# A change to a kernel

A Trainium2 kernel in raw Bass. Each change is traced through the code before it is run; then its result is given, and at the end why.

## The inputs

The reference program's inputs, by name, type and shape:

~~~text
x: float32 [8, 512, 256]
ctx_768: float32 [8, 1024, 192]
L0_xattn_w_q: float32 [256, 1024]
L0_xattn_w_kv: float32 [192, 2048]
L0_xattn_w_out: float32 [1024, 256]
L0_xattn_b_out: float32 [256]
L0_ffn_Wr: float32 [256, 8]
L0_ffn_br: float32 [8]
L0_ffn_W1: float32 [8, 256, 256]
L0_ffn_b1: float32 [8, 256]
L0_ffn_W2: float32 [8, 256, 256]
L0_ffn_b2: float32 [8, 256]
L1_xattn_q_w: float32 [256, 256]
L1_xattn_q_b: float32 [256]
L1_xattn_k_w: float32 [256, 192]
L1_xattn_k_b: float32 [256]
L1_xattn_v_w: float32 [256, 192]
L1_xattn_v_b: float32 [256]
L1_xattn_o_w: float32 [256, 256]
L1_xattn_o_b: float32 [256]
L1_ffn_W_in: float32 [256, 1024]
L1_ffn_b_in: float32 [1024]
L1_ffn_W_out: float32 [1024, 256]
L1_ffn_b_out: float32 [256]
~~~

## The kernel

This version passes the check below. Parts that the changes do not touch are left out, as marked.

~~~python
from contextlib import ExitStack
import concourse.bass as bass
from concourse import mybir
F32 = mybir.dt.float32
F32R = mybir.dt.float32r
I32 = mybir.dt.int32
U32 = mybir.dt.uint32
ALU = mybir.AluOpType
ACT = mybir.ActivationFunctionType
AX = mybir.AxisListType
P = 128
B, NQ, D = 8, 512, 256
NK, DC = 1024, 192
DC1 = DC - P
QT = NQ // P
KT = NK // P
DCH = D // P
# ... lines 18 to 21 left out
MS = 4 * QT
RING = 4
NE = 8
FT = D // P
H1, HD1 = 16, 16
NG, GH = 4, 4
QD = 32
# ... lines 29 to 49 left out
    for qt in range(QT):
# ... lines 51 to 53 left out
    for qt in range(QT):
# ... lines 55 to 59 left out
    for qt in range(QT):
# ... lines 61 to 65 left out
def first_attention(nc, ident, ident_r, ones, mhalf, d, wk_parts, ctx_parts, x_next):
    with ExitStack() as ctx:
        def sb(name, shape, dt=F32):
            return ctx.enter_context(nc.sbuf_tensor("a0_" + name, shape, dt))
        def psum(name, shape):
            return ctx.enter_context(nc.psum_tensor("a0_" + name, shape, F32))
        def sem(name):
            return ctx.enter_context(nc.semaphore("a0_" + name))
# ... lines 74 to 79 left out
        wv = sb("wv", [P, 4, H0 * HD0], F32R)
        wq = sb("wq", [P, 2, DCH, P])
# ... lines 82 to 89 left out
        xnT = sb("xnT", [P, DCH, NQ])
# ... lines 91 to 96 left out
        prob = sb("prob", [P, RING, 2, NQ])
# ... lines 98 to 104 left out
        qz = sb("qz", [P, 2, NQ], F32R)
        mhalves = sb("mhalves", [P, QT, 2, 2])
        mcol = sb("mcol", [P, QT, HD0 + 2], F32R)
        ps_t = [psum(f"t{i}", [P, 2, NQ]) for i in range(2)]
        ps_m = psum("m", [P, 2, 512])
        ps_o = psum("o", [P, NQ])
        ps_x = psum("x", [P, NQ])
# ... lines 112 to 114 left out
        s_raw = sem("raw_weights")
        s_wh = sem("weights_high")
        s_wl = sem("weights_low")
# ... lines 118 to 124 left out
        s_const = sem("const")
        s_ctx = sem("ctx_loaded")
# ... lines 127 to 132 left out
        s_xnT = sem("xnT_ready")
        s_vps = sem("v_projected")
        s_va = sem("v_kept_by_act")
        s_vd = sem("v_kept_by_dve")
        s_kq = sem("kq_projected")
        s_hi = sem("kq_split_hi")
        s_lo = sem("kq_split_lo")
# ... lines 140 to 161 left out
        raw_v = oT[:, 0:4, :].rearrange("p (c a) n -> p c (a n)", c=2)
# ... lines 163 to 168 left out
        block = ctx.enter_context(nc.Block())
        @block.sync
        def _(sp):
# ... lines 172 to 185 left out
            def stack(nx, loading=None):
                u = nx.set
                heads = (slice(0, HD0), slice(HD0, P))
                def move(dst, src):
                    sp.dma_start(dst.bitcast(F32), src.bitcast(F32)).then_inc(s_stk, 16)
                if not (isinstance(nx.g, int) and nx.g < 2):
                    sp.wait_ge(s_qk, KT * nx.g - KT)
                elif loading is not None:
                    sp.wait_ge(s_kq, 3 * loading.g - 3)
                if loading is not None:
                    load_w(loading, loading.p)
                sp.wait_ge(s_hi, 3 * nx.g + 2)
                for hd in range(2):
                    move(q_hl[heads[0], u, hd, :], qz[heads[hd], hd, :])
                    move(q_hm[heads[0], u, hd, :], qz[heads[hd], hd, :])
                sp.wait_ge(s_lo, 3 * nx.g + 2)
                for hd in range(2):
                    move(q_hl[heads[1], u, hd, :], ql_n[heads[hd], :])
                sp.wait_ge(s_hi, 3 * nx.g + 3)
                for hd in range(2):
                    move(k_hh[heads[0], u, hd, :], kh_n[heads[hd], :])
                    move(k_hh[heads[1], u, hd, :], kh_n[heads[hd], :])
                sp.wait_ge(s_lo, 3 * nx.g + 3)
                for hd in range(2):
                    move(k_lm[heads[0], u, hd, :], kl_n[heads[hd], :])
# ... lines 211 to 277 left out
        def _(pe):
            def turn_queries(b):
                pe.wait_ge(s_ln, 14 * (b + 1))
                for c in range(DCH):
                    for qt in range(QT):
                        mm = pe.transpose(ps_m[:, c, qt * P:(qt + 1) * P], xn[:, qt, c * P:(c + 1) * P],
                                          ident[:])
                mm.then_inc(s_tr, 1)
            def project_k(pr):
                u = pr.set
                for n in range(2):
                    keys = slice(n * 512, (n + 1) * 512)
# ... lines 290 to 320 left out
            def scores(pr, t, among=None):
                u = pr.set
                keys = slice(t * P, (t + 1) * P)
# ... lines 324 to 357 left out
            def attend(pr, nx, nn, turned=None):
                todo = [(nx, c) for c in range(MS)] if nx is not None else []
                def maxima(count):
                    for _ in range(min(count, len(todo))):
                        max_scores(*todo.pop(0))
# ... lines 363 to 400 left out
            def project_v(b, t):
                if t >= 2:
                    pe.wait_ge(s_va if t % 2 == 0 else s_vd, KT // 2 * b + t // 2)
                for n in range(2):
                    cols = slice(n * 512, (n + 1) * 512)
# ... lines 406 to 441 left out
            first = pair(0, 0)
# ... lines 443 to 461 left out
        def _(act):
# ... lines 463 to 471 left out
            def split_high_q(nx):
# ... lines 473 to 475 left out
                for hd in range(2):
                    rows = slice(hd * HD0, (hd + 1) * HD0)
# ... lines 478 to 486 left out
            def split_context_high(b, c):
                act.wait_ge(s_ctx, 32 * (b + 1))
# ... lines 489 to 493 left out
            def attend(pr, nx, nn, turned=None):
                for t in range(KT):
                    exps(pr, t)
                    if turned is not None and t in (4, 6):
                        if t == 4:
                            act.wait_ge(s_kq, 3 * NP * turned)
# ... lines 500 to 509 left out
            def keep_turned(b):
                act.wait_ge(s_tr, b + 1)
                nc.scalar.copy(xnT[:], ps_m[:]).then_inc(s_xnT, 1)
            def keep_v(b, t):
                act.wait_ge(s_vps, KT * b + t + 1)
# ... lines 515 to 539 left out
            act.wait_ge(s_raw, 64)
            for whole, high, second, _low in split_tasks():
                nc.scalar.copy(high, whole).then_inc(s_wh, 1)
                if second is not None:
                    nc.scalar.copy(second, whole).then_inc(s_wh, 1)
# ... lines 545 to 548 left out
            first = pair(0, 0)
# ... lines 550 to 561 left out
        def _(dve):
            rows = [x_in[:, qt, :] for qt in range(QT)]
            first_rows = [x_res[:, qt, :] for qt in range(QT)]
            def split_context_low(b, c):
                dve.wait_ge(s_ch, 2 * b + c + 1)
                if c == 0:
                    low, whole, high = ctx_low[:], ctx_raw[:, 0, :], ctx_high[:]
                else:
                    low, whole, high = ctx_tail[DC1:P, :], ctx_raw[0:DC1, 1, :], ctx_tail[0:DC1, :]
                nc.vector.tensor_tensor(low, whole, high, ALU.subtract).then_inc(s_cl, 1)
            def split_low(nx):
                for hd in range(2):
                    dve.wait_ge(s_hi, 3 * nx.g + 1 + hd)
                    rows = slice(hd * HD0, (hd + 1) * HD0)
                    nc.vector.tensor_tensor(ql_n[rows, :], ps_x[rows, :], qz[rows, hd, :],
                                            ALU.subtract).then_inc(s_lo, 1)
                dve.wait_ge(s_hi, 3 * nx.g + 3)
                nc.vector.tensor_tensor(kl_n[:], ps_m[:].rearrange("p a n -> p (a n)"), kh_n[:],
                                        ALU.subtract).then_inc(s_lo, 1)
# ... lines 581 to 585 left out
            def join_max(nx):
                dve.wait_ge(s_max, MS * (nx.g + 1))
                dve.wait_ge(s_mrow, nx.g)
                nc.vector.tensor_reduce(mcol[:, :, HD0:HD0 + 2], mhalves[:], AX.X, ALU.max).then_inc(s_mcol, 1)
            def invert(pr, qt):
# ... lines 591 to 593 left out
                cols = slice(qt * P, (qt + 1) * P)
                nc.vector.reciprocal(recip[:, cols], ps_x[:, cols]).then_inc(s_rec, 1)
# ... lines 596 to 618 left out
            def keep_v(b, t):
                dve.wait_ge(s_vps, KT * b + t + 1)
# ... lines 621 to 651 left out
            for n, (whole, high, _second, low) in enumerate(split_tasks()):
                dve.wait_ge(s_wh, n // 2 * 3 + n % 2 + 1)
                nc.vector.tensor_tensor(low, whole, high, ALU.subtract).then_inc(s_wl, 1)
            first = pair(0, 0)
# ... lines 656 to 668 left out
        def _(pool):
# ... lines 670 to 686 left out
            def add_probs(g):
                acc = prob_sum[:]
                for t in range(1, KT):
# ... lines 690 to 694 left out
                    nc.gpsimd.tensor_tensor(acc, prob[:, (t - 1) % RING] if t == 1 else acc,
                                            prob[:, t % RING], ALU.add).then_inc(s_acc, 1)
# ... lines 697 to 711 left out
            pool.wait_ge(s_const, 32)
# ... lines 713 to 715 left out
def experts(nc, x_sb, ident, mhalf, d, x_before):
    with ExitStack() as ctx:
        def sb(name, shape, dt=F32):
            return ctx.enter_context(nc.sbuf_tensor("e_" + name, shape, dt))
        def psum(name, shape):
            return ctx.enter_context(nc.psum_tensor("e_" + name, shape, F32))
        def sem(name):
            return ctx.enter_context(nc.semaphore("e_" + name))
# ... lines 724 to 741 left out
        xnT = sb("xnT", [P, DCH, B * NQ])
# ... lines 743 to 746 left out
        bias = sb("bias", [P, D])
# ... lines 748 to 751 left out
        s_const = sem("const")
# ... lines 753 to 764 left out
        s_xnT = sem("xnT_ready")
# ... lines 766 to 771 left out
        block = ctx.enter_context(nc.Block())
        @block.sync
        def _(sp):
# ... lines 775 to 777 left out
            sp.dma_start(wr[:], d["wr"].rearrange("(c k) n -> k c n", k=P)).then_inc(s_const, 16)
            sp.dma_start(br[:], d["br"]).then_inc(s_const, 16)
# ... lines 780 to 810 left out
        def _(pe):
# ... lines 812 to 816 left out
            pe.wait_ge(s_const, 32)
# ... lines 818 to 820 left out
            def turn_rows(b):
                pe.wait_ge(s_ln, 14 * (b + 1))
                pe.wait_ge(s_xnT, b)
# ... lines 824 to 827 left out
            def two_batches(i, last):
                for u in range(2):
                    b = 2 * i + u
                    pe.wait_ge(s_xnT, b + 1)
# ... lines 832 to 857 left out
        def _(act):
            def keep_turned(b):
                act.wait_ge(s_tr, b + 1)
                nc.scalar.copy(xnT[:, :, bass.ds(b * NQ, NQ)], ps_tr[:]).then_inc(s_xnT, 1)
            def two_batches(i, last):
                for u in range(2):
                    b = 2 * i + u
                    for n in range(4):
# ... lines 866 to 869 left out
                        nc.scalar.activation(hT[:, n // 2, n % 2, :], ps_h[:, n % 2, :], ACT.Gelu,
                                             bias=b1[:, u, n // 2, n % 2:n % 2 + 1]).then_inc(s_g, 1)
# ... lines 872 to 878 left out
        def _(dve):
# ... lines 880 to 891 left out
            dve.wait_ge(s_const, 32)
# ... lines 893 to 920 left out
        def _(pool):
# ... lines 922 to 926 left out
            def two_batches(i, last):
                for u in range(2):
# ... lines 929 to 934 left out
                    nc.gpsimd.tensor_tensor(bias[:], b2[:, u, 0, :], b2[:, u, 1, :], ALU.add).then_inc(s_bt, 1)
# ... lines 936 to 946 left out
def second_attention(nc, x_sb, ident, ident_r, mhalf, d, ctx_parts, x_dram, spare, s_win, s_xs):
    with ExitStack() as ctx:
        def sb(name, shape, dt=F32):
            return ctx.enter_context(nc.sbuf_tensor("a1_" + name, shape, dt))
        def psum(name, shape):
            return ctx.enter_context(nc.psum_tensor("a1_" + name, shape, F32))
        def sem(name):
            return ctx.enter_context(nc.semaphore("a1_" + name))
        RB = 3
        VW = HD1 + 2
# ... lines 957 to 967 stand in the diff
        stats = sb("stats", [P, QT, 6])
        mv = sb("mv", [P, QT, 2])
        veps = sb("veps", [P, QT])
        rstd = sb("rstd", [P, QT])
        xn = spare[:, 0:QT, :]
        xnT = spare[:, QT:2 * QT, :].rearrange("p (c a) f -> p c (a f)", c=DCH)
        v_all = sb("v_all", [P, KT, H1, VW])
        vh = sb("vh", [P, 2, NK], F32R)
        vl = sb("vl", [P, 2, NK], F32R)
        qh = sb("qh", [P, 2, NQ], F32R)
        ql = sb("ql", [P, 2, NQ], F32R)
        qz = sb("qz", [P, 2, GH, NQ], F32R)
        vs = sb("vs", [P, 2, GH, NK], F32R)
        qs = sb("qs", [P, 2, GH, NQ], F32R)
        prob = sb("prob", [P, RB, GH, NQ])
        o_rows = sb("o_rows", [P, JQ, QD])
        recip = sb("recip", [P, JQ])
        o_n = sb("o_n", [P, NG, D])
        oT = prob[:, 1, 0:2, :]
        mhalfs = sb("mhalves", [P, 2, QT, GH, 2])
        mcol = sb("mcol", [P, QT, 3 * QD + GH], F32R)
        ps_t = [psum(f"t{i}", [P, 2, NQ]) for i in range(2)]
        ps_m = psum("m", [P, 2, 512])
        ps_o = psum("o", [P, NQ])
        ps_x = psum("x", [P, NQ])
# ... lines 993 to 999 stand in the diff
        s_ln = sem("ln_steps")
        s_rstd = sem("rstd")
        s_bias = sem("bias_added")
        s_tr = sem("transposed")
        s_xnT = sem("xnT_ready")
        s_vps = sem("v_projected")
        s_vk = sem("v_kept")
        s_kq = sem("vq_projected")
        s_hi = sem("vq_split_hi")
        s_lo = sem("vq_split_lo")
        s_st = [sem("stacked0"), sem("stacked1")]
        s_qz = sem("queries_spread")
        s_oz = sem("o_zeroed")
        s_sel = sem("selectors")
        s_fill = sem("fills")
        s_mx = sem("max_scores")
        s_max = sem("max_taken")
# ... lines 1017 to 1025 left out
        s_otr = sem("o_transposed")
        s_ot = sem("oT_ready")
        s_out = sem("out_projected")
# ... lines 1029 to 1071 stand in the diff
                                 ctx_parts[bass.ds(b, 1), :, c, :].rearrange("a p k -> p (a k)")
# ... lines 1073 to 1108 stand in the diff
            batch(B - 1, 0)
        @block.tensor
        def _(pe):
            def turn_queries(b, c, bank=ps_x[:]):
                pe.wait_ge(s_ln, 14 * (b + 1))
# ... lines 1114 to 1144 stand in the diff
                for qt in range(QT):
                    mm = pe.matmul(ps_x[0:3 * QD + GH, qt * P:(qt + 1) * P], mcol[:, qt, :], ident_r[:],
                                   start=True, stop=True)
                mm.then_inc(s_mrow, 1)
            def scores(G, u, t, j):
                keys = slice(t * P, (t + 1) * P)
# ... lines 1151 to 1154 left out
                for h in range(2):
                    mm = pe.matmul(ps_t[j][:, h, :], vs[:, u, 2 * j + h, keys], qs[:, u, 2 * j + h, :],
                                   start=True, stop=True)
                mm.then_inc(s_qk, 1)
            def probs_v(G, n, t):
                pe.wait_ge(s_exp, 2 * KT * G + 2 * t + 2)
                for h in range(GH):
                    mm = pe.matmul(ps_o[QD * h:QD * h + VW, :], v_all[:, t, GH * n + h, :],
                                   prob[:, t % RB, h, :], start=(t == 0), stop=(t == KT - 1))
                mm.then_inc(s_pv, 1)
            def attend(b, n, left):
                G, u = NG * b + n, n % 2
                todo = list(range(CMB)) if n < NG - 1 or left else []
# ... lines 1168 to 1179 stand in the diff
                    scores(G, u, t, 1)
                    if t < KT - 1:
                        maxima(1)
                    if t == 1:
                        pe.wait_ge(s_oraw, G)
                    if t >= 1:
# ... lines 1186 to 1208 stand in the diff
                if t >= 4:
                    pe.wait_ge(s_vk, KT * b + t - 3)
                o = ps_t[t % 2][:, t // 2 % 2, 0:D]
                for step, (context, piece, rows) in enumerate(ctx_weights):
                    mm = pe.matmul(o, context[:, t * P:(t + 1) * P], wv[0:rows, piece, :],
                                   start=(step == 0), stop=(piece == 3))
                mm.then_inc(s_vps, 1)
            def turn_outputs(b):
                for n in range(NG):
                    pe.wait_ge(s_on, NG * b + n + 1)
                    for c in range(DCH):
                        mm = pe.transpose(ps_m[:, c, n * P:(n + 1) * P], o_n[:, n, c * P:(c + 1) * P], ident[:])
                mm.then_inc(s_otr, 1)
            def batch(b, left):
# ... lines 1223 to 1225 left out
                if left:
# ... lines 1227 to 1230 left out
                    pe.wait_ge(s_mkept, 2 * NG * (b + 1) + 2)
# ... lines 1232 to 1234 left out
                for qt in range(QT):
                    for c in range(DCH):
                        mm = pe.matmul(out_banks[qt][:, 0:D], oT[:, c, qt * P:(qt + 1) * P],
                                       wo[:, c, :], start=(c == 0), stop=(c == DCH - 1))
# ... lines 1239 to 1241 left out
            for c in range(DCH):
                turn_queries(0, c, first_banks[c])
            pe.wait_ge(s_ctx, 48)
            pe.wait_ge(s_wl, 2)
            pe.wait_ge(s_wh, 3)
            pe.wait_ge(s_fill, 1)
            for c in range(3):
                if c < DCH:
# ... lines 1250 to 1267 stand in the diff
            pe.wait_ge(s_oz, 1)
            for b in range(B - 2):
                batch(b, 2)
# ... lines 1271 to 1273 left out
        def _(act):
            def exps(G, t, j):
                act.wait_ge(s_qk, 2 * KT * G + 2 * t + j + 1)
# ... lines 1277 to 1288 stand in the diff
                               bank.rearrange("p (r j) -> p r j", j=JQ)).then_inc(s_xnT, 1)
            def keep_max_rows(G, u):
                act.wait_ge(s_mrow, G + 1)
                for j in range(2):
                    nc.scalar.copy(qs[3 * QD:3 * QD + GH, u, 2 * j:2 * j + 2, :],
                                   ps_x[3 * QD:3 * QD + GH, :].unsqueeze(1).to_broadcast([GH, 2, NQ])
# ... lines 1295 to 1310 stand in the diff
                for n in range(NG):
                    attend(b, n, left)
                act.wait_ge(s_otr, b + 1)
                nc.scalar.copy(oT[:], ps_m[:]).then_inc(s_ot, 1)
            tasks = list(split_tasks())
            def split_weights(which):
                for whole, high, second, _low in which:
                    nc.scalar.copy(high, whole).then_inc(s_wh, 1)
                    if second is not None:
                        nc.scalar.copy(second, whole).then_inc(s_wh, 1)
            def fill_selectors(u, h):
                nc.scalar.mul(vs[3 * QD:P, u, h, :],
# ... lines 1323 to 1343 stand in the diff
                batch(b, 2)
            batch(B - 2, 1)
            batch(B - 1, 0)
        @block.vector
# ... lines 1348 to 1359 stand in the diff
                dve.wait_ge(s_mx, CMB * G + c + 1)
                nc.vector.tensor_reduce(mhalfs[:, u, qt, h, k:k + 1], ps_m[:, k, :], AX.X, ALU.max
                                        ).then_inc(s_max, 1)
            def combine(G, u):
                dve.wait_ge(s_max, CMB * (G + 1))
                dve.wait_ge(s_mrow, G)
                nc.vector.tensor_tensor(mcol[:, :, 3 * QD:3 * QD + GH], mhalfs[:, u, :, :, 0], mhalfs[:, u, :, :, 1], ALU.max
# ... lines 1367 to 1371 left out
            def divide(G, n):
                dve.wait_ge(s_oraw, G + 1)
                nc.vector.reciprocal(recip[:], o_rows[:, :, HD1]).then_inc(s_rec, 1)
                dve.wait_ge(s_rec, G + 1)
                nc.vector.tensor_tensor(o_n[:, n, :].rearrange("p (j f) -> p j f", j=JQ), o_rows[:, :, 0:HD1],
                                        recip[:].unsqueeze(2).to_broadcast([P, JQ, HD1]), ALU.mult
# ... lines 1378 to 1394 stand in the diff
                    keep_o(G - 1)
                    divide(G - 1, n - 1)
            def keep_v(b, t):
                dve.wait_ge(s_vps, KT * b + t + 1)
                nc.vector.tensor_tensor(v_all[:, t, :, 0:HD1],
                                        ps_t[t % 2][:, t // 2 % 2, 0:D].rearrange("p (h f) -> p h f", h=H1),
                                        bv[:].rearrange("p (h f) -> p h f", h=H1), ALU.add).then_inc(s_vk, 1)
            def normalise_batch(b):
                normalise_rows(nc, dve, rows_of(b), stats, mv, veps, rstd, xn, s_ln, s_rstd, b, b + 1)
            def batch(b, left):
                for n in range(NG):
                    attend(b, n, left)
                keep_o(NG * b + NG - 1)
                divide(NG * b + NG - 1, NG - 1)
                if left:
                    for t in range(KT):
                        keep_v(b + 1, t)
                        if left == 2 and t == 3:
                            dve.wait_ge(s_tr, DCH * (b + 2))
# ... lines 1414 to 1419 left out
            def split_weights(which):
                for n in which:
                    whole, high, _second, low = tasks[n]
                    dve.wait_ge(s_wh, n // 2 * 3 + n % 2 + 1)
                    nc.vector.tensor_tensor(low, whole, high, ALU.subtract).then_inc(s_wl, 1)
            tasks = list(split_tasks())
# ... lines 1426 to 1441 stand in the diff
            normalise_batch(1)
            for b in range(B - 2):
                batch(b, 2)
            batch(B - 2, 1)
# ... lines 1446 to 1454 stand in the diff
                pool.wait_ge(s_ln, 14 * b + 10)
                nc.gpsimd.tensor_tensor(rstd[:], veps[:], mhalf[:, 0:QT], ALU.pow).then_inc(s_rstd, 1)
# ... lines 1457 to 1463 stand in the diff
            pool.wait_ge(s_fill, FILLS)
            pool.wait_ge(s_const, 16 * NCONST)
            def add_bias(b):
# ... lines 1467 to 1474 left out
def quantised_layer(nc, ident, ones, mhalf, d, x_dram, out, spare, s_win, s_xs):
    x_view = x_dram.rearrange("(t p) f -> p t f", p=P)
    out_view = out.rearrange("(t p) f -> p t f", p=P)
    with ExitStack() as ctx:
        def sb(name, shape, dt=F32, to=ctx):
            return to.enter_context(nc.sbuf_tensor("f_" + name, shape, dt))
# ... lines 1481 to 1499 left out
        def psum(name, shape, to=ctx):
            return to.enter_context(nc.psum_tensor("f_" + name, shape, F32))
        def sem(name):
            return ctx.enter_context(nc.semaphore("f_" + name))
# ... lines 1504 to 1519 left out
        def whole_amax(block, key, cols, steps, turned):
            part, row, low, every, scale, inv = amax[key]
            @block.tensor
            def _(pe):
# ... lines 1524 to 1526 left out
                pe.matmul(ps_a[:, P:P + 1], ones[0:1, :], low[:], start=True, stop=True).then_inc(turned, 1)
            @block.vector
            def _(dve):
                nc.vector.tensor_reduce(part[:], cols[:], AX.X, ALU.max).then_inc(steps, 1)
# ... lines 1531 to 1533 left out
                nc.vector.tensor_scalar(low[:], row[:], TINY, None, ALU.max).then_inc(steps, 1)
# ... lines 1535 to 1545 left out
        with ExitStack() as ab:
            win = sb("win", [P, DCH, FF], F32R, to=ab)
            xnT = sb("xnT", [P, DCH, B * NQ], to=ab)
            with ExitStack() as a:
# ... lines 1550 to 1567 left out
                s_xnT = sem("xnT_ready")
                with nc.Block() as block:
# ... lines 1570 to 1584 left out
                    def _(pe):
# ... lines 1586 to 1593 left out
                        with pe.Fori(0, B // 2) as i:
                            for u in range(2):
                                b = 2 * i + u
                                pe.wait_ge(s_xn, QT * (b + 1))
                                pe.wait_ge(s_xnT, b)
# ... lines 1599 to 1604 left out
                    def _(act):
# ... lines 1606 to 1608 left out
                        with act.Fori(0, B) as b:
                            act.wait_ge(s_tr, b + 1)
                            nc.scalar.copy(xnT[:, :, bass.ds(b * NQ, NQ)], ps_tr[:]).then_inc(s_xnT, 1)
# ... lines 1612 to 1660 left out
            with nc.Block() as block:
                @block.vector
                def _(dve):
                    def rounded(b):
                        cols = xnT[:, :, bass.ds(b * NQ, NQ)]
                        nc.vector.tensor_scalar(cols, cols, amax["x"][4][:], MAGIC, ALU.mult, ALU.add
                                                ).then_inc(s_xi, 1)
                    def low(b, u):
# ... lines 1669 to 1710 left out
                def _(act):
                    def high(b, u):
                        act.wait_ge(s_xi, b + 1)
                        nc.scalar.activation(x_high[:, u], xnT[:, :, bass.ds(b * NQ, NQ)], ACT.Identity,
                                             bias=minus_magic[:]).then_inc(s_xh, 1)
                    def gelus(b):
                        for ft in range(FFT):
                            act.wait_ge(s_h, FFT * b + ft + 1)
                            nc.scalar.activation(hid[:, ft, bass.ds(b * NQ, NQ)], ps_h[:, ft % 4, :], ACT.Gelu,
                                                 bias=bin_[:, ft:ft + 1], scale=h_scale[:, ft:ft + 1]
# ... lines 1721 to 1732 left out
        CT = 2
        CH = FFT // CT
        AHEAD = 3
# ... lines 1736 to 1749 left out
        s_st = [sem("out_stored0"), sem("out_stored1")]
        def tiles(b, first, n):
            return hid[:, first:first + n, bass.ds(b * NQ, NQ)]
        with nc.Block() as block:
            @block.sync
            def _(sp):
                for u in range(2):
                    sp.dma_start(xo[:, u], x_view[:, u * QT:(u + 1) * QT, :]).then_inc(s_xl[u], 16)
                with sp.Fori(0, B // 2 - 1) as i:
                    for u in range(2):
                        b = 2 * i + u
                        sp.wait_ge(s_o, QT * (b + 1))
                        sp.dma_start(out_view[:, bass.ds(b * QT, QT), :], xo[:, u]).then_inc(s_st[u], 16)
                        sp.wait_ge(s_st[u], 16 * (i + 1))
                        sp.dma_start(xo[:, u], x_view[:, bass.ds((b + 2) * QT, QT), :]).then_inc(s_xl[u], 16)
                for b in (B - 2, B - 1):
                    for qt in range(0, QT, 2):
                        sp.wait_ge(s_o, QT * b + qt + 2)
                        sp.dma_start(out_view[:, b * QT + qt:b * QT + qt + 2, :], xo[:, b % 2, qt:qt + 2]
                                     ).then_inc(s_st[b % 2], 16)
                for u in range(2):
                    sp.wait_ge(s_st[u], 16 * (B // 2 + 1))
            @block.vector
            def _(dve):
                def rounded(b, k):
                    cols = tiles(b, CT * k, CT)
                    nc.vector.tensor_scalar(cols, cols, amax["h"][4][:], MAGIC, ALU.mult, ALU.add
                                            ).then_inc(s_r, 1)
                def low(b, k):
# ... lines 1779 to 1789 left out
                def batch(b, u, before, after):
                    for k in range(CH):
                        ahead = (b, k + AHEAD) if k < CH - AHEAD else (b + 1, k + AHEAD - CH)
# ... lines 1793 to 1806 left out
            def _(act):
                def whole(b, k):
# ... lines 1809 to 1811 left out
                    nc.scalar.activation(h_int[:, CT * k:CT * (k + 1), :], tiles(b, CT * k, CT), ACT.Identity,
                                         bias=minus_magic[:]).then_inc(s_w, 1)
                def high(b, k):
# ... lines 1815 to 1866 left out
def build(nc, d, out):
    with ExitStack() as ctx:
        def sb(name, shape, to=ctx, dt=F32):
            return to.enter_context(nc.sbuf_tensor(name, shape, dt))
# ... lines 1871 to 1893 left out
def layouts(x, ctx_768, L0_xattn_w_q, L0_xattn_w_kv, L0_xattn_w_out, L0_xattn_b_out,
            L0_ffn_Wr, L0_ffn_br, L0_ffn_W1, L0_ffn_b1, L0_ffn_W2, L0_ffn_b2,
            L1_xattn_q_w, L1_xattn_q_b, L1_xattn_k_w, L1_xattn_k_b, L1_xattn_v_w, L1_xattn_v_b,
            L1_xattn_o_w, L1_xattn_o_b, L1_ffn_W_in, L1_ffn_b_in, L1_ffn_W_out, L1_ffn_b_out):
    import numpy as np
# ... lines 1899 to 1908 stand in the diff
        "ctxT": c(ctx_768.transpose(0, 2, 1)),
        "wq": c(L0_xattn_w_q.reshape(D, NP, P).transpose(1, 0, 2)),
        "wk": c(L0_xattn_w_kv[:, :inner].reshape(DC, NP, P).transpose(1, 0, 2)),
        "wv": c(L0_xattn_w_kv[:, inner:]),
        "wout": c(L0_xattn_w_out),
        "bout": rows(L0_xattn_b_out),
        "wr": c(L0_ffn_Wr),
        "br": c(np.broadcast_to(L0_ffn_br, (B, NE))),
        "w1": c(L0_ffn_W1),
# ... lines 1918 to 1928 stand in the diff
        "winT": c(L1_ffn_W_in.T),
        "wout2": c(L1_ffn_W_out),
        "b_in": c(L1_ffn_b_in.reshape(FFT, P).T),
        "b_out2": rows(L1_ffn_b_out),
    }
def kernel(**inputs):
    import numpy as np
    import concourse.bacc as bacc
    from concourse.bass_utils import run_bass_kernel_spmd
    arrays = layouts(**{k: np.asarray(v) for k, v in inputs.items()})
    nc = bacc.Bacc("TRN2", target_bir_lowering=False, num_devices=1)
    d = {name: nc.dram_tensor(f"in_{name}", a.shape, mybir.dt.from_np(a.dtype), kind="ExternalInput").ap()
# ... lines 1941 to 1945 left out
~~~

## The check

Each version is built for the chip and then run in the instruction-level simulator with its race detector on. The run must end, and the outputs must be finite and agree with the reference within bounds. A version can fail by a data race, a semaphore race, a deadlock, NaN or inf, wrong values, a read of memory that it has not written, or a refusal by the build. The simulator fills memory that was never written with NaN and refuses most reads of bytes that still belong to an earlier tile.

## Change 1, to the kernel above

~~~diff
--- before.py
+++ after.py
@@ -957,11 +957,10 @@
         ctx_high = sb("ctx_high", [P, NK], F32R)
         ctx_low = sb("ctx_low", [P, NK], F32R)
         ctx_tail = sb("ctx_tail", [P, NK], F32R)
-        wqp = sb("wqp", [P, DCH, NG, P])
-        wvp = sb("wvp", [P, 4, NG, P], F32R)
+        wq = sb("wq", [P, DCH, 2, P])
         wv = sb("wv", [P, 4, D], F32R)
-        bqp = sb("bqp", [P, NG])
-        bvp = sb("bvp", [P, NG])
+        bqp = sb("bqp", [P, 2])
+        bvp = sb("bvp", [P, 2])
         bv = sb("bv", [P, D])
         wo = sb("wo", [P, DCH, D])
         bo = sb("bo", [P, D])
@@ -993,7 +992,6 @@
         out_banks = [ps_o[:], ps_x[:], ps_m[:, 0, :], ps_m[:, 1, :]]
         s_const = sem("const")
         s_raw = sem("raw_weights")
-        s_rawv = sem("raw_value_weights")
         s_wh = sem("weights_high")
         s_wl = sem("weights_low")
         s_ctx = sem("ctx_loaded")
@@ -1029,43 +1027,48 @@
         s_x = sem("x_updated")
         NCONST = 6
         CMB = 2 * QT * GH
-        LOWS = (11, 20, 29)
+        V_LOWS = (11, 24)
+        Q_LOW = 25
+        TURNS_KEPT, V_KEPT, Q_KEPT = (0, 2), (1, 4), 4
+        TURNS, V_AT, Q_AT = (0, 2), (1, 4), 4
         STACK = 6 * GH * 16
         ctx_weights = ((ctx_high[:], 0, P), (ctx_low[:], 0, P), (ctx_high[:], 1, P),
                        (ctx_tail[:], 2, P), (ctx_tail[:], 3, P))
-        FILLS = 8
+        FILLS = 9
         SPREAD = 16 * GH
         first_banks = [ps_x[:], ps_m[:, 0, :], ps_m[:, 1, :]]
-        FIRST_PROJECTIONS = (1, 8, 15)
-        raw_p = prob[:, 0, 0:2, :]
+        FIRST_PROJECTIONS = (1, 8)
         raw_v = prob[:, 1, 0, :].rearrange("p (c n) -> p c n", c=2)
         def split_tasks():
-            for raw, out in ((raw_p, wvp[:].rearrange("p c g n -> p c (g n)")), (raw_v, wv)):
-                yield raw[:, 0, :], out[:, 0, :], None, out[:, 1, :]
-                yield raw[0:DC1, 1, :], out[0:DC1, 2, :], out[DC1:P, 2, :], out[0:DC1, 3, :]
+            yield raw_v[:, 0, :], wv[:, 0, :], None, wv[:, 1, :]
+            yield raw_v[0:DC1, 1, :], wv[0:DC1, 2, :], wv[DC1:P, 2, :], wv[0:DC1, 3, :]
         block = ctx.enter_context(nc.Block())
         @block.sync
         def _(sp):
-            sp.dma_start(raw_p[:, 0], d["v1_wp"][0:P].rearrange("p g n -> p (g n)")).then_inc(s_raw, 16)
-            sp.dma_start(raw_p[0:DC1, 1], d["v1_wp"][P:DC].rearrange("p g n -> p (g n)")).then_inc(s_raw, 16)
-            def spread(G, u):
-                sp.wait_ge(s_hi, 3 * G + 3)
+            sp.dma_start(raw_v[:, 0], d["v1_w"][0:P]).then_inc(s_raw, 16)
+            sp.dma_start(raw_v[0:DC1, 1], d["v1_w"][P:DC]).then_inc(s_raw, 16)
+            def rows_of_head(u, h):
+                return slice(HD1 * (GH * u + h), HD1 * (GH * u + h + 1))
+            def spread(G):
+                u, k = G % 2, G // 2
+                sp.wait_ge(s_hi, 3 * k + 3)
                 for h in range(GH):
-                    rows = slice(QD * h, QD * (h + 1))
-                    sp.dma_start(qz[rows, u, h, :].bitcast(F32), qh[rows, u, :].bitcast(F32)).then_inc(s_qz, 16)
-            def stack(G, n, u, first=False):
-                if first:
-                    sp.wait_ge(s_lo, 3 * G + 3)
+                    rows = rows_of_head(u, h)
+                    sp.dma_start(qz[rows, u, h, :].bitcast(F32), qh[rows, k % 2, :].bitcast(F32)).then_inc(s_qz, 16)
+            def stack(G):
+                u, k = G % 2, G // 2
+                if k == 0:
+                    sp.wait_ge(s_lo, 3)
                 else:
                     sp.wait_ge(s_mkept, 2 * G)
                 for h in range(GH):
-                    rows = slice(QD * h, QD * (h + 1))
+                    rows = rows_of_head(u, h)
                     for dst, src in ((0, vh), (1, vh), (2, vl)):
-                        sp.dma_start(vs[QD * dst:QD * (dst + 1), u, h, :].bitcast(F32),
-                                     src[rows, u, :].bitcast(F32)).then_inc(s_st[u], 16)
+                        sp.dma_start(vs[QD * dst:QD * dst + HD1, u, h, :].bitcast(F32),
+                                     src[rows, k % 2, :].bitcast(F32)).then_inc(s_st[u], 16)
                     for dst, src in ((0, qh), (1, ql), (2, qh)):
-                        sp.dma_start(qs[QD * dst:QD * (dst + 1), u, h, :].bitcast(F32),
-                                     src[rows, u, :].bitcast(F32)).then_inc(s_st[u], 16)
+                        sp.dma_start(qs[QD * dst:QD * dst + HD1, u, h, :].bitcast(F32),
+                                     src[rows, k % 2, :].bitcast(F32)).then_inc(s_st[u], 16)
             def load_context(b):
                 for c, part in enumerate((ctx_high, ctx_low, ctx_tail)):
                     sp.dma_start(part[:].bitcast(F32),
@@ -1073,36 +1076,32 @@
                                  ).then_inc(s_ctx, 16)
             def batch(b, left):
                 G = NG * b
-                spread(G + 2, 0)
-                stack(G + 2, 2, 0)
                 if left:
-                    sp.wait_ge(s_kq, 3 * (G + 3) + 2)
+                    sp.wait_ge(s_kq, 3 * (2 * b + 1) + 2)
+                    sp.wait_ge(s_vps, KT * (b + 1))
                     load_context(b + 1)
-                spread(G + 3, 1)
-                stack(G + 3, 3, 1)
-                if left:
-                    spread(G + 4, 0)
-                    stack(G + 4, 0, 0)
-                    spread(G + 5, 1)
-                    stack(G + 5, 1, 1)
-                else:
-                    sp.wait_ge(s_kq, 3 * NG * B)
+                for g in range(G + 2, G + 6):
+                    if g < NG * B:
+                        spread(g)
+                        stack(g)
+                if not left:
+                    sp.wait_ge(s_kq, 3 * 2 * B)
                     sp.dma_start(spare[:], d["winT"].rearrange("(t p) k -> p t k", p=P)).then_inc(s_win, 16)
                 sp.wait_ge(s_x, QT * (b + 1))
                 sp.dma_start(x_dram.rearrange("(t p) f -> p t f", p=P)[:, bass.ds(b * QT, QT), :],
                              x_sb[:, bass.ds(b * QT, QT), :]).then_inc(s_xs, 16)
             load_context(0)
-            sp.dma_start(wqp[:], d["q1_wp"].rearrange("(c k) g n -> k c g n", k=P)).then_inc(s_const, 16)
+            sp.dma_start(wq[:], d["q1_w"].rearrange("(c k) g n -> k c g n", k=P)).then_inc(s_const, 16)
             for t, a in ((bqp, "q1_b"), (bvp, "v1_bp"), (bv, "v1_b"), (bo, "o1_b")):
                 sp.dma_start(t[:], d[a]).then_inc(s_const, 16)
-            sp.dma_start(raw_v[:, 0], d["v1_w"][0:P]).then_inc(s_rawv, 16)
-            sp.dma_start(raw_v[0:DC1, 1], d["v1_w"][P:DC]).then_inc(s_rawv, 16)
             sp.dma_start(wo[:], d["o1_w"].rearrange("(c p) n -> p c n", p=P)).then_inc(s_const, 16)
-            sp.wait_ge(s_fill, 3)
-            spread(0, 0)
-            stack(0, 0, 0, first=True)
-            spread(1, 1)
-            stack(1, 1, 1, first=True)
+            sp.wait_ge(s_fill, 2)
+            spread(0)
+            sp.wait_ge(s_fill, 4)
+            stack(0)
+            spread(1)
+            sp.wait_ge(s_fill, 7)
+            stack(1)
             for b in range(B - 2):
                 batch(b, 2)
             batch(B - 2, 1)
@@ -1114,31 +1113,32 @@
                 for qt in range(QT):
                     mm = pe.transpose(bank[:, qt * P:(qt + 1) * P], xn[:, qt, c * P:(c + 1) * P], ident[:])
                 mm.then_inc(s_tr, 1)
-            def project(G, n, c, between=None, bank=None):
-                if bank is None and c > 0:
-                    pe.wait_ge(s_lo, 3 * G + c)
+            def project(k, c, between=None, bank=None):
+                if bank is None and c == 1:
+                    pe.wait_ge(s_lo, 3 * k + 1)
                 out = ps_x[:] if bank is None else bank
+                cols = slice(P * (k % 2), P * (k % 2 + 1))
                 if c < 2:
                     keys = slice(c * 512, (c + 1) * 512)
                     for step, (context, piece, rows) in enumerate(ctx_weights):
-                        mm = pe.matmul(out, wvp[0:rows, piece, n, :], context[:, keys],
+                        mm = pe.matmul(out, wv[0:rows, piece, cols], context[:, keys],
                                        start=(step == 0), stop=(piece == 3))
                         if between and step == 2:
                             between(1)
                     mm.then_inc(s_kq, 1)
                 else:
-                    pe.matmul(out, wqp[:, 0, n, :], xnT[:, 0, :], start=True, stop=False)
+                    pe.matmul(out, wq[:, 0, k % 2, :], xnT[:, 0, :], start=True, stop=False)
                     if between:
                         between(1)
-                    pe.matmul(out, wqp[:, 1, n, :], xnT[:, 1, :], start=False, stop=True).then_inc(s_kq, 1)
+                    pe.matmul(out, wq[:, 1, k % 2, :], xnT[:, 1, :], start=False, stop=True).then_inc(s_kq, 1)
             def max_scores(G, u, c):
                 qt, h, k = c // (2 * GH), c // 2 % GH, c % 2
                 if c == 0:
-                    pe.wait_ge(s_hi, 3 * G + 3)
+                    pe.wait_ge(s_hi, 3 * (G // 2) + 3)
                     pe.wait_ge(s_qz, SPREAD * (G + 1))
                 if c >= 2:
                     pe.wait_ge(s_max, CMB * G + c - 1)
-                pe.matmul(ps_m[:, k, :], qz[:, u, h, qt * P:(qt + 1) * P], vh[:, u, k * 512:(k + 1) * 512],
+                pe.matmul(ps_m[:, k, :], qz[:, u, h, qt * P:(qt + 1) * P], vh[:, G // 2 % 2, k * 512:(k + 1) * 512],
                           start=True, stop=True).then_inc(s_mx, 1)
             def max_rows(G, u):
                 pe.wait_ge(s_mc, G + 1)
@@ -1168,12 +1168,26 @@
                 def maxima(count):
                     for _ in range(min(count, len(todo))):
                         max_scores(G + 1, (n + 1) % 2, todo.pop(0))
-                ahead = n < NG - 2 or left
+                block = (G + 3) // 2 if n % 2 else G // 2 + 1
+                ahead = block < 2 * B
+                def pieces(t):
+                    if ahead and n == 2 and t in TURNS:
+                        if t == TURNS[1]:
+                            pe.wait_ge(s_xnT, DCH * (b + 1) + 1)
+                        turn_queries(b + 1, TURNS.index(t))
+                    if ahead and n % 2 == 0 and t == Q_AT:
+                        if n == 2:
+                            pe.wait_ge(s_xnT, DCH * (b + 2))
+                        project(block, 2, maxima)
+                        maxima(1)
+                    if ahead and n % 2 and t in V_AT:
+                        if n == 1:
+                            pe.wait_ge(s_ctx, 48 * (b + 2))
+                        project(block, V_AT.index(t), maxima)
                 maxima(2)
                 pe.wait_ge(s_st[u], STACK * (2 * b + n // 2 + 1))
                 for t in range(KT):
-                    odd = t in (1, 3, 5)
-                    if odd:
+                    if t:
                         maxima(1)
                     scores(G, u, t, 0)
                     maxima(1)
@@ -1186,23 +1200,11 @@
                         probs_v(G, n, t - 1)
                         if t < KT - 1:
                             maxima(1)
-                    if ahead and n == 2 and t in (0, 2):
-                        if t == 2:
-                            pe.wait_ge(s_lo, 3 * (G + 2) + 1)
-                        turn_queries(b + 1, t // 2)
-                    if odd:
-                        if ahead:
-                            if n == 2 and t < 5:
-                                pe.wait_ge(s_xnT, DCH * (b + 1) + t // 2 + 1)
-                                pe.wait_ge(s_ctx, 48 * (b + 2))
-                            project(G + 2, (n + 2) % NG, t // 2, maxima)
-                        else:
-                            maxima(1)
-                        maxima(1)
-                assert not todo
+                    pieces(t)
+                maxima(len(todo))
                 if n < NG - 1 or left:
                     if ahead:
-                        pe.wait_ge(s_lo, 3 * (G + 3))
+                        pe.wait_ge(s_lo, 3 * block + (2 if n % 2 else 3))
                     max_rows(G + 1, (n + 1) % 2)
                 probs_v(G, n, KT - 1)
             def project_v(b, t):
@@ -1250,18 +1252,15 @@
                     pe.wait_ge(s_xnT, c + 1)
                 else:
                     pe.wait_ge(s_const, 16 * NCONST)
-                project(0, 0, c, bank=first_banks[c])
-            pe.wait_ge(s_wl, 4)
-            pe.wait_ge(s_wh, 6)
-            pe.wait_ge(s_fill, 2)
+                project(0, c, bank=first_banks[c])
             for t in range(KT):
                 project_v(0, t)
             pe.wait_ge(s_lo, 3)
             for c in range(CMB):
                 max_scores(0, 0, c)
                 if c in FIRST_PROJECTIONS:
-                    project(1, 1, FIRST_PROJECTIONS.index(c))
-            pe.wait_ge(s_lo, 6)
+                    project(1, FIRST_PROJECTIONS.index(c))
+            pe.wait_ge(s_lo, 5)
             pe.wait_ge(s_fill, FILLS)
             max_rows(0, 0)
             pe.wait_ge(s_sel, 2 * GH)
@@ -1277,12 +1276,11 @@
                 act.wait_ge(s_pv, KT * (G + 1) + t - RB + 1)
                 nc.scalar.activation(prob[:, t % RB, 2 * j:2 * j + 2, :], ps_t[j][:, :, :], ACT.Exp,
                                      scale=SCALE1).then_inc(s_exp, 1)
-            def split_high(G, n, c, bank=ps_x[:]):
-                u = n % 2
-                act.wait_ge(s_kq, 3 * G + c + 1)
-                out = vh[:, u, c * 512:(c + 1) * 512] if c < 2 else qh[:, u, :]
+            def split_high(k, c, bank=ps_x[:]):
+                act.wait_ge(s_kq, 3 * k + c + 1)
+                out = vh[:, k % 2, c * 512:(c + 1) * 512] if c < 2 else qh[:, k % 2, :]
                 nc.scalar.activation(out, bank, ACT.Identity,
-                                     bias=(bvp if c < 2 else bqp)[:, n:n + 1]).then_inc(s_hi, 1)
+                                     bias=(bvp if c < 2 else bqp)[:, k % 2:k % 2 + 1]).then_inc(s_hi, 1)
             def keep_turned(b, c, bank=ps_x[:]):
                 act.wait_ge(s_tr, DCH * b + c + 1)
                 nc.scalar.copy(xnT[:, c, :].rearrange("p (j r) -> p r j", j=JQ),
@@ -1295,16 +1293,19 @@
                                    ).then_inc(s_mkept, 1)
             def attend(b, n, left):
                 G, u = NG * b + n, n % 2
-                ahead = n < NG - 2 or left
+                block = (G + 3) // 2 if n % 2 else G // 2 + 1
+                ahead = block < 2 * B
                 if ahead:
                     act.wait_ge(s_st[u], STACK * (2 * b + n // 2 + 1))
                 for t in range(KT):
                     exps(G, t, 0)
                     exps(G, t, 1)
-                    if ahead and n == 2 and t in (0, 2):
-                        keep_turned(b + 1, t // 2)
-                    if ahead and t in (1, 3, 5):
-                        split_high(G + 2, (n + 2) % NG, t // 2)
+                    if ahead and n == 2 and t in TURNS_KEPT:
+                        keep_turned(b + 1, TURNS_KEPT.index(t))
+                    if ahead and n % 2 == 0 and t == Q_KEPT:
+                        split_high(block, 2)
+                    if ahead and n % 2 and t in V_KEPT:
+                        split_high(block, V_KEPT.index(t))
                 if n < NG - 1 or left:
                     keep_max_rows(G + 1, (n + 1) % 2)
             def batch(b, left):
@@ -1323,21 +1324,17 @@
                               ident[3 * QD:P, 3 * QD + h:3 * QD + h + 1].to_broadcast([QD, NK]), -1.0
                               ).then_inc(s_sel, 1)
             act.wait_ge(s_raw, 32)
-            split_weights(tasks[0:2])
+            split_weights(tasks)
             for c in range(DCH):
                 keep_turned(0, c, first_banks[c])
             act.wait_ge(s_const, 16 * NCONST)
-            split_high(0, 0, 0, first_banks[0])
-            act.wait_ge(s_rawv, 32)
-            split_weights(tasks[2:4])
-            for c in (1, 2):
-                split_high(0, 0, c, first_banks[c])
             for c in range(3):
+                split_high(0, c, first_banks[c])
+            for c in range(2):
                 fill_selectors(0, c)
-                split_high(1, 1, c)
-            fill_selectors(0, 3)
-            for h in range(GH):
-                fill_selectors(1, h)
+                split_high(1, c)
+            for u, h in ((0, 2), (0, 3), (1, 0), (1, 1), (1, 2), (1, 3)):
+                fill_selectors(u, h)
             act.wait_ge(s_fill, FILLS)
             keep_max_rows(0, 0)
             for b in range(B - 2):
@@ -1348,12 +1345,11 @@
         def _(dve):
             def rows_of(b):
                 return [x_sb[:, bass.ds(b * QT + qt, 1), :].rearrange("p a f -> p (a f)") for qt in range(QT)]
-            def split_low(G, n, c, bank=ps_x[:]):
-                u = n % 2
-                dve.wait_ge(s_hi, 3 * G + c + 1)
+            def split_low(k, c, bank=ps_x[:]):
+                dve.wait_ge(s_hi, 3 * k + c + 1)
                 half = slice(c * 512, (c + 1) * 512)
-                high, low = (vh[:, u, half], vl[:, u, half]) if c < 2 else (qh[:, u, :], ql[:, u, :])
-                nc.vector.scalar_tensor_tensor(low, bank, (bvp if c < 2 else bqp)[:, n:n + 1], high,
+                high, low = (vh[:, k % 2, half], vl[:, k % 2, half]) if c < 2 else (qh[:, k % 2, :], ql[:, k % 2, :])
+                nc.vector.scalar_tensor_tensor(low, bank, (bvp if c < 2 else bqp)[:, k % 2:k % 2 + 1], high,
                                                ALU.add, ALU.subtract).then_inc(s_lo, 1)
             def take_max(G, u, c):
                 qt, h, k = c // (2 * GH), c // 2 % GH, c % 2
@@ -1378,17 +1374,17 @@
                                         ).then_inc(s_on, 1)
             def attend(b, n, left):
                 G, u = NG * b + n, n % 2
-                ahead = n < NG - 2 or left
+                block = (G + 3) // 2 if n % 2 else G // 2 + 1
+                ahead = block < 2 * B
+                lows = {} if not ahead else dict(zip(V_LOWS, range(2))) if n % 2 else {Q_LOW: 2}
                 if n < NG - 1 or left:
                     for c in range(CMB):
                         if c == 2 and n > 0:
                             keep_o(G - 1)
                         if c == 5 and n > 0:
                             divide(G - 1, n - 1)
-                        if ahead and c in LOWS:
-                            if c == LOWS[0]:
-                                dve.wait_ge(s_st[u], STACK * (2 * b + n // 2 + 1))
-                            split_low(G + 2, (n + 2) % NG, LOWS.index(c))
+                        if c in lows:
+                            split_low(block, lows[c])
                         take_max(G + 1, (n + 1) % 2, c)
                     combine(G + 1, (n + 1) % 2)
                 elif n > 0:
@@ -1426,16 +1422,14 @@
             normalise_batch(0)
             split_weights((0, 1))
             dve.wait_ge(s_const, 16 * NCONST)
-            split_low(0, 0, 0, first_banks[0])
-            split_weights((2, 3))
-            for c in (1, 2):
-                split_low(0, 0, c, first_banks[c])
+            for c in range(3):
+                split_low(0, c, first_banks[c])
             nc.vector.memset(ps_o[:], 0.0).then_inc(s_oz, 1)
             for t in range(KT):
                 keep_v(0, t)
             for c in range(CMB):
                 if c - 3 in FIRST_PROJECTIONS:
-                    split_low(1, 1, FIRST_PROJECTIONS.index(c - 3))
+                    split_low(1, FIRST_PROJECTIONS.index(c - 3))
                 take_max(0, 0, c)
             combine(0, 0)
             dve.wait_ge(s_tr, DCH)
@@ -1446,9 +1440,10 @@
             batch(B - 1, 0)
         @block.gpsimd
         def _(pool):
-            fills = [(wvp[DC1:P, 3].bitcast(F32), 0.0), (wv[DC1:P, 3].bitcast(F32), 0.0),
-                     (qz[:].bitcast(F32), 0.0), (mcol[:, :, 0:3 * QD].bitcast(F32), 0.0),
-                     (qs[3 * QD:P, 0].bitcast(F32), 0.0), (qs[3 * QD:P, 1].bitcast(F32), 0.0),
+            fills = [(wv[DC1:P, 3].bitcast(F32), 0.0), (qz[:].bitcast(F32), 0.0),
+                     (vs[0:3 * QD, 0].bitcast(F32), 0.0), (qs[:, 0].bitcast(F32), 0.0),
+                     (mcol[:, :, 0:3 * QD].bitcast(F32), 0.0),
+                     (vs[0:3 * QD, 1].bitcast(F32), 0.0), (qs[:, 1].bitcast(F32), 0.0),
                      (v_all[:, :, :, HD1:VW], 0.0), (v_all[:, :, :, HD1:HD1 + 1], 1.0)]
             assert len(fills) == FILLS
             def rstd_of(b):
@@ -1457,7 +1452,7 @@
             for n, (part, value) in enumerate(fills):
                 if n:
                     pool.wait_ge(s_fill, n)
-                if n == 2:
+                if n == 1:
                     rstd_of(0)
                     pool.wait_ge(s_rstd, 1)
                 nc.gpsimd.memset(part, value).then_inc(s_fill, 1)
@@ -1899,10 +1894,6 @@
     c = np.ascontiguousarray
     rows = lambda v: c(np.broadcast_to(v, (P, v.shape[-1])))
     inner = H0 * HD0
-    def pad(v):
-        out = np.zeros((v.shape[0], H1, QD), v.dtype)
-        out[:, :, :HD1] = v.reshape(v.shape[0], H1, HD1)
-        return out.reshape(v.shape[0], H1 * QD)
     return {
         "ident": np.eye(P, dtype=np.float32),
         "x": c(x.reshape(B * NQ, D)),
@@ -1918,11 +1909,10 @@
         "w2": c(L0_ffn_W2),
         "b1": c(L0_ffn_b1.reshape(NE, FT, P).transpose(0, 2, 1)),
         "b2": c(np.broadcast_to(L0_ffn_b2[:, None, :], (NE, P, D))),
-        "q1_wp": pad(L1_xattn_q_w.T).reshape(D, NG, P),
-        "v1_wp": pad(L1_xattn_v_w.T).reshape(DC, NG, P),
+        "q1_w": c(L1_xattn_q_w.T).reshape(D, 2, P),
         "v1_w": c(L1_xattn_v_w.T),
-        "q1_b": c(pad(L1_xattn_q_b[None]).reshape(NG, P).T),
-        "v1_bp": c(pad(L1_xattn_v_b[None]).reshape(NG, P).T),
+        "q1_b": c(L1_xattn_q_b.reshape(2, P).T),
+        "v1_bp": c(L1_xattn_v_b.reshape(2, P).T),
         "v1_b": rows(L1_xattn_v_b),
         "o1_w": c(L1_xattn_o_w.T),
         "o1_b": rows(L1_xattn_o_b),
~~~

### Trace

1. The hunks in order.
- Buffers: `wqp`, `wvp` go; `wq` is [P, DCH, 2, P]; `bqp`, `bvp` become [P, 2]; `s_rawv` goes.
- Constants: `V_LOWS`, `Q_LOW`, `TURNS`, `V_AT`, `Q_AT`, FILLS 9, `FIRST_PROJECTIONS` (1, 8).
- sync: raw loads, `spread(G)`, `stack(G)` with 16-row copies, `load_context` waits, initial fill waits.
- tensor: `project(k, c)` on `ps_x`, `max_scores` indices, `pieces`, final `s_lo` waits, prologue.
- scalar: `split_high(k, c)`, prologue, `attend`. vector: `split_low`, `attend`, prologue.
- gpsimd: fills of `vs`, `qs`. Host: unpadded arrays.

2. Shapes. Block k covers batch k // 2, half k % 2, that is 8 heads of 16 rows, so two groups G = 2k and 2k+1. `rows_of_head(u, h)` with u = G % 2 gives rows 16(4u+h), up to 128. A batch has 4 groups and 2 blocks. `split_high` index k % 2 picks the bias column, and `vh[:, k % 2]` the slot. `q1_b.reshape(2, P).T` gives [P, 2]; `wq[:, c, k%2, :]` has features in natural order. `wv[:, piece, cols]` takes the same 128 columns. Consistent.

3. Zero rows. The `qz` matmul contracts 128 rows of `qz[:, u, h]` with all of `vh[:, G//2%2]`. `spread` writes only rows 16(4u+h), and slot (u, h) always uses those rows, so the zeros from the fill stay. In `vs` and `qs`, each 32-row band has 16 head rows; the upper 16 rows come from fills `vs[0:96, u]` and `qs[:, u]`. The selector rows 96 to 127 of `vs` come from `fill_selectors`; `qs[96:100]` from `keep_max_rows`; rows 100 up stay zero. Head rows and zeros agree.

4. Initial fill order. fills: 1 wv, 2 qz, 3 vs0, 4 qs0, 5 mcol, 6 vs1, 7 qs1, 8, 9 v_all. `spread(0)` waits 2, `stack(0)` 4, `spread(1)` needs qz only, `stack(1)` 7. `keep_max_rows(0,0)` waits FILLS on Activation. PE `project(0, 0)` waits `s_fill` 1, `s_wl` 2, `s_wh` 3. `split_tasks` now yields two tasks: s_wh 1 for task 0, 2 more for task 1; s_wl 2. Fill 1 writes `wv[64:128, 3]`, while the DVE low writes rows 0 to 63; disjoint. Does `wv[DC1:P, 2]` come from the second copy? Yes, s_wh 3. The DVE wait formula gives 1 for n=0 and 2 for n=1. `keep_v(0, t)` needs v_all columns 0:HD1, disjoint from fills 8 and 9. PE `probs_v` runs after FILLS.

5. `prob` as raw area. `raw_v` is `prob[:, 1, 0]`, 512 columns as 2 by 256. Its first later write is exps at t = 1, which on Activation needs `s_qk` from PE after `s_fill`; PE waited `s_wl` 2 earlier. Ordered.

6. Prologue on PE: `project(0, c, bank=first_banks[c])`; the banks hold transposes that `keep_turned(0, c, first_banks[c])` reads. c = 0 waits `s_xnT` 1, c = 1 waits 2, c = 2 uses `ps_m[:, 1]`. Then `project_v(0, t)` uses `ps_t`. Next `pe.wait_ge(s_lo, 3)` precedes max_scores into `ps_m`. `project(1, 0)` at c = 1 writes `ps_x`, last read by split_low(0, 0), covered by s_lo 3. `project(1, 1)` waits s_lo >= 4. After it, `s_lo >= 5` before `max_rows`. DVE: split_low(1, 0) at c = 4, before take_max 4; s_hi 4 needs Activation split_high(1, 0). PE at c = 8 waits s_lo 4; it needs take_max up to c-2 = 6, and DVE reaches it. split_low(1, 1) at c = 11. PE reaches c = 8 and issues project at once. No cycle.

7. Block 1's query part (c = 2) is made in attend n = 0 of batch 0: block = G // 2 + 1 = 1. In n = 1: block = (1+3)//2 = 2, V parts. n = 2: 2//2+1 = 2, Q part. n = 3: (3+3)//2 = 3, V parts. Next batch G = 4, n = 0: block 3, Q part. So s_kq runs V0, V1, Q in order, count 3k + c + 1. `ahead` is block < 16, where `G` may be a loop expression: in the loop `block < 2 * B` needs a value. b in `for b in range(B - 2)` is a Python int, so G is an int. Good.

8. Slot reuse of `vh[:, k % 2]`. Block 2 V split_high at n = 1 (G = 1) writes vh slot 0, read by stack(0), stack(1) (block 0) and max_scores for G = 0, 1. Activation waits `s_st[1] >= STACK * 1` at attend n = 1; stack(1) done; max_scores(1) ran during attend 0. Activation in attend(0,0) ends with keep_max_rows(1), which follows PE max_rows after all maxima of G 1 through DVE. stack(0) done, observed in attend 0. `split_low` by DVE writes vl slot 0: the DVE waits s_hi 3k+c+1, issued after Activation's s_st wait. Block 2 Q at n = 2 writes qh slot 0, whose spread(0), spread(1) feed max_scores earlier, PE waited s_qz. Activation waits s_st[0] >= 2 STACK, that is stack(2). Fine.
Block 3 V at n = 3 writes slot 1, read by stack(2), stack(3), and max for G = 2, 3. Activation waits s_st[1] >= 2 STACK, that is stack(3). Fine. Block 3 Q at G = 4, n = 0: `qh` slot 1 was read by spread(2), spread(3), stack(2), stack(3), all done. For n = 0 the wait s_st[0] is stack(4).

9. sync order. Batch 0: wait s_kq >= 3*1+2 = 5 and s_vps >= KT*(b+1) = 8, then load_context(1), then groups 2 to 5. Context readers are projection of blocks 0 and 1 V (s_kq 5) and project_v(0). Both happen in the prologue. So the load can start. For b = 1: s_kq >= 11, which is block 3 V second; that is issued at n = 3 of batch 0. s_vps >= 16 is project_v(1, t), at the end of batch 0. The wait precedes spread(6), not spread(4), spread(5), which the b = 0 loop did. PE before the end of batch 0 needs stack up to 4 only after. The context for block 2 (wait s_ctx 96 at n = 1) was loaded at batch 0 start. Ordered. For the last batch the load is skipped.

10. Does stack(2) hold data in time? spread(2) waits s_hi 3*1+3 = 6, block 1 Q, made at n = 0, t = 4 on PE. But max_scores for G + 1 at attend n = 1 is G 2, and its first call in attend n = 1 waits s_hi 6, s_qz SPREAD*3. In attend n = 0 the maxima are for G = 1. Good. stack(2) waits s_mkept 4, set by keep_max_rows(1) at the end of attend 0. It overwrites vs slot 0, read by scores(0).

11. Is that last read done when stack(2) writes? keep_max_rows(1) follows Activation's exps(0), which waited every s_qk of G = 0. spread(2) overwrites `qz` slot 0, whose readers are max_scores for G = 0; s_hi 6 comes from Activation, behind PE's block 1 Q projection during attend 0, after those. For spread(3): u = 1, k = 1, wait s_hi 6 only, with overwriting of `qz[:, 1]` read by max_scores for G = 1, which run during attend 0, both before and after the Q projection. The sync queue runs spread(2), stack(2), spread(3); stack(2) has waited s_mkept 4, and this needs s_mrow of G 1, s_mc and all maxima of G = 1. Closed. spread(4): block 2, s_hi 9; after stack(3) waited s_mkept 6, max G = 2 done. spread(5): after stack(4), s_mkept 8, max G = 3 done. Good.

12. Maxima counts with `todo` of 32. Each attend: maxima(2), then per t: 1 for t ≥ 1 (7), 1 after scores j = 0 (8), 1 if t < 7 (7), 1 for 1 ≤ t < 7 (6): total 30 plus pieces; remainder `maxima(len(todo))`. All done. During pieces on n odd: project V uses `ps_x` at t = 1 and 4. At Q_AT, `project(block, 2, maxima)`.

13. `ps_x` guards. At n = 1: project(2, 0) at t = 1: prior `ps_x` use is max_rows(G+1) from attend 0, read by keep_max_rows(2 increments) on Activation. PE at t = 1 has scores(1, t = 1), whose wait lies in left-out lines, yet probs_v(G, n, 0) waits s_exp 2KT*G + 2, set by exps(1, 0), issued after keep_max_rows(1) on strict FIFO. Its second exp starts after the copies were issued; ScalarE completes in queue order. `split_low` of block 1 Q: PE waited s_lo 6 before max_rows. Good. project(2, 1) waits s_lo 7, then max_rows waits 3*2+2 = 8.
At n = 2: turn_queries(1, 0) at t = 0 writes `ps_x`, with probs_v at t - 1 not run.

14. At n = 2, t = 0: last users of `ps_x` are max_rows(2) at the end of attend 1, read by keep_max_rows(2). The order in attend is scores(t = 0, j = 0), scores j = 1, then `pieces(0)`. The scores(G = 2, t = 0) waits are in left-out lines, but scores must use qs rows written by keep_max_rows, so `s_mkept` is waited there (both halves j = 0 and 1 before their scores). The passing code ran turn_queries at the same point. The rows read are those copies. Closed as far as printed. Turn 1 at t = 2: waits s_xnT DCH*(b+1)+1 = 3, the copy of turn 0. Old code needed s_lo for its projection between; none now. Q at t = 4 waits s_xnT 4, copy of turn 1. `xnT` itself: keep_turned(1) writes xnT at n = 2, last read by block 1 Q on PE at n = 0. Activation waited s_kq 6 then. Next batch: keep_turned(2) at n = 2, G = 6; last reader block 3 Q at G = 4, n = 0. But block 3 belongs to batch 1, xnT holds batch 1. Good. DVE rewrites xn after s_tr DCH*(b+2), unchanged.

15. Deadlock in DVE attend: `V_LOWS` (11, 24), `Q_LOW` 25. Odd n: PE issues project(·, 0) at t = 1. Count before: 2 at start, t = 0: 1+1 = 4; t = 1: 1, 1, 1, 1 gives 8, then inside project one more at step 2 (9). PE maximum c waits take_max c-2. Split_low at DVE c = 11 needs project 0 done: issued with ≤ 9 maxima. Fine. project(·, 1) at t = 4: t = 2: 12 or 13, t = 3: 17, t = 4: 21; then wait s_lo first: DVE has reached 11, fine; inside one maximum gives 22. DVE at 24 needs takes 0 to 23, and PE at c = 24 needs take 22. Project 1 was issued earlier. Fine. Even n: Q at t = 4: 4, 8, 12, 16, 20, then 21, 22; DVE c = 25 comes after. Fine. Activation split_high at t = 4 comes after exps(t = 4), whose scores precede. exps t waits s_pv for t - 3, served by probs_v(t-3) before. Fine.

16. Last batches. b = 6 with left = 1: attend n = 3, block (27+3)//2 = 15, ahead. b = 7: G = 28, n = 0: block 15, Q part, ahead. n = 1: (29+3)//2 = 16, not ahead. n = 2: G = 30, 16, not ahead. Activation's `ahead` agrees. In the last batch sync: groups 30, 31; then s_kq 48 = 3*16, reached at G = 28; `spare` holds xnT, so the winT load follows its last reader. xn of `spare` was read by turns earlier. The sync `s_mkept` waits 60 and 62: keep_max_rows(29), (30) happen. Good.

17. `split_low` dropped its s_st wait in DVE. For `vl` slot 0 at n = 1: s_hi 7 is incremented by Activation after its s_st[1] wait, but stack(0) used s_st[0], waited in attend 0, also transitive. For `ql` slot k % 2 at n even: block 2 at n = 2; stack(1) read ql slot 0, s_st[1] was waited at attend 1. Closed. Alignment: a DMA may start at any of the 16-row marks; engines start at 0, 32, 64, 96. `vs[0:96]` memset starts at 0. Fine. Two [P,1] biases share partition start 0.

18. Weighing. SBUF shrinks. The riskiest access is `spread(3)` over `qz[:, 1]` while group 1 maxima remain; `sp.wait_ge(s_mkept, 2 * G)` in stack(2) closes it. The forecast is a pass, with residual doubt in the left-out waits around `turn_queries`.

Verdict before the run: it passes the check (chance of passing: 80 in 100).

### Result

The version failed with a semaphore race.

~~~text
SemaphoreRace: SP (I-6063) increments semaphore 188:a1_queries_spread from 64 to 80 and is not ordered after PE (I-7125)'s wait for it >= 64, which can be met by SP (I-6032) (incremented it to 16), SP (I-6033) (incremented it to 32), SP (I-6034) (incremented it to 48), SP (I-6035) (incremented it to 64) and also by SP (I-6033) (incremented it to 32), SP (I-6034) (incremented it to 48), SP (I-6035) (incremented it to 64) and this update: on hardware the wait may pass after either.
~~~

## Trying a fix

The message names `s_qz`: SP, in `spread(1)`, raises it from 64 to 80 with no order after PE's wait for 64 in `max_scores(0, 0, 0)`. That wait counts the four copies of `spread(0)`, but three of them plus one of `spread(1)` also make 64. The line `sp.wait_ge(s_hi, 3 * k + 3)` set this off: groups 0 and 1 now share block 0, so both ask for only 3, where group 1 used to need 6, reached after PE's wait. The slip recurs: `spread(3)` follows `s_mkept` 4, but PE waits for group 2's copies only afterwards. A repair must separate adjacent groups' copies at every pair. One semaphore per parity does that. Delaying odd spreads would cure only half of the neighbours unless every spread gained a wait.

~~~diff
--- before.py
+++ after.py
@@ -1007,5 +1007,5 @@
         s_lo = sem("vq_split_lo")
         s_st = [sem("stacked0"), sem("stacked1")]
-        s_qz = sem("queries_spread")
+        s_qz = [sem("queries_spread0"), sem("queries_spread1")]
         s_oz = sem("o_zeroed")
         s_sel = sem("selectors")
@@ -1055,5 +1055,5 @@
                 for h in range(GH):
                     rows = rows_of_head(u, h)
-                    sp.dma_start(qz[rows, u, h, :].bitcast(F32), qh[rows, k % 2, :].bitcast(F32)).then_inc(s_qz, 16)
+                    sp.dma_start(qz[rows, u, h, :].bitcast(F32), qh[rows, k % 2, :].bitcast(F32)).then_inc(s_qz[u], 16)
             def stack(G):
                 u, k = G % 2, G // 2
@@ -1136,5 +1136,5 @@
                 if c == 0:
                     pe.wait_ge(s_hi, 3 * (G // 2) + 3)
-                    pe.wait_ge(s_qz, SPREAD * (G + 1))
+                    pe.wait_ge(s_qz[u], SPREAD * (G // 2 + 1))
                 if c >= 2:
                     pe.wait_ge(s_max, CMB * G + c - 1)
~~~

Each wait now counts only copies of its own parity. The next even spread follows `s_hi` from a query projection that PE issues after its wait; the next odd one follows `s_mkept`, set after `max_rows` of the previous odd group. The semaphore total equals that of the passing kernel, since `s_rawv` went. Likely no left-out line uses `s_qz`. What remains is a second fault hidden by this one, in bank reuse of `ps_x` or the moved waits. Chance of passing: 82 in 100.

The patched version passed the check.

The run confirms the shared count as the fault and parity semaphores as a cure; the version was not run on a chip. No ordering wait is added, so the copies keep their overlap; the price is one more semaphore. The try's "would cure only half of the neighbours" is false: even spreads already follow PE's previous wait, so a wait on `s_mx` before odd spreads alone is another place. "Likely no left-out line uses `s_qz`" was a guess.

## Why change 1 failed

The rule is in the message, and the Trainium skill's DMA page states it too: two DMAs in flight on one semaphore can fill the count early, and stale data was seen on trn2. A chip is thus exposed to the same race; its numerical effect was not run.

Before the change, the `s_hi` wait at `3 * G + 3` rose with every group, and that kept each group's copies behind PE's wait for the group before.

The trace in hindsight. No step set the increments of `s_qz` against its waits. Step 10 quoted the threshold `SPREAD*3` and wrote "Good" without asking which copies can reach it; `spread(3)` can supply part of that count. For groups 0 and 1, step 4 came closest: "`spread(1)` needs qz only" looked at the fill and left out the semaphore and its waiter. Step 11 tested `spread(3)` only for overwritten bytes in `qz[:, 1]`, and step 18 named that the riskiest access. Step 8 took "PE waited s_qz" as proof that the copies had landed, which assumes that every increment belongs to the right group.

Step 14 also closed the `ps_x` reuse on a presumed `s_mkept` wait that is not printed. The patched version keeps that code and passed, so the check found no fault there.

To carry over. When a change makes two groups of DMAs ready on one earlier count, list every increment of each completion semaphore they share, and check that the later group's increments are ordered after the consumer's wait for the earlier group, or after all the increments which that wait counts. Checking reuse of the bytes does not cover this.
